# A change to a kernel

A Trainium2 kernel in raw Bass. Each change is traced through the code before it is run; then its result is given, and at the end why.

## The inputs

From the reference program:

~~~python
kernel_name = 'mk_xattn_ffn_d1_seqx_r8_4c5127'
~~~

The reference program's inputs, by name, type and shape:

~~~text
x: float32 [32, 64, 256]
ctx_2048: float32 [32, 64, 256]
L0_xattn_ln_w: float32 [256]
L0_xattn_ln_b: float32 [256]
L0_xattn_wq: float32 [2048, 256]
L0_xattn_wq_scale: float32 []
L0_xattn_q_in_scale: float32 [256]
L0_xattn_wqx: float32 [2048, 256]
L0_xattn_wqx_scale: float32 []
L0_xattn_qx_in_scale: float32 [256]
L0_xattn_wk: float32 [1024, 256]
L0_xattn_wk_scale: float32 []
L0_xattn_k_in_scale: float32 [256]
L0_xattn_wv: float32 [1024, 256]
L0_xattn_wv_scale: float32 []
L0_xattn_v_in_scale: float32 [256]
L0_xattn_w_kv_x: float32 [2048, 256]
L0_xattn_qln_w: float32 [128]
L0_xattn_qln_b: float32 [128]
L0_xattn_kln_w: float32 [128]
L0_xattn_kln_b: float32 [128]
L0_xattn_qxln_w: float32 [128]
L0_xattn_qxln_b: float32 [128]
L0_xattn_kxln_w: float32 [128]
L0_xattn_kxln_b: float32 [128]
L0_xattn_wproj: float32 [256, 4096]
L0_xattn_proj_w_scale: float32 []
L0_xattn_proj_in_scale: float32 []
L0_xattn_proj_smooth: float32 [4096]
L0_ffn_router_w: float32 [256, 8]
L0_ffn_w1: float32 [8, 256, 1024]
L0_ffn_w2: float32 [8, 512, 256]
L0_ffn_w_gate: float32 [256, 1024]
L0_ffn_w_up: float32 [256, 1024]
L0_ffn_w_down: float32 [1024, 256]
~~~

## The kernel

This version passes the check below. Parts that the changes do not touch are left out, as marked.

~~~python
from contextlib import ExitStack
import concourse.bass as bass
from concourse import mybir
F32 = mybir.dt.float32
F16 = mybir.dt.float16
BF16 = mybir.dt.bfloat16
U16 = mybir.dt.uint16
U32 = mybir.dt.uint32
I32 = mybir.dt.int32
ALU = mybir.AluOpType
ACT = mybir.ActivationFunctionType
AX = mybir.AxisListType
RADD = bass.bass_isa.ReduceOp.add
RMAX = bass.bass_isa.ReduceOp.max
P = 128
B, S, H = 32, 64, 256
T = B * S
NT = T // P
KT = H // P
D = 128
NH, G = 16, 8
HPG = NH // G
BANK = 512
HC = BANK // D
NK, NQ, NV = G // HC, NH // HC, G // HC
NN = 3
GU = 4
NG = 2 * (NK + NQ + NV)
KP = 2 * NH
EPS = 1e-5
SCALE = float(D) ** -0.5
FP8_MAX = 448.0
DOWN = 2.0 ** -8
MAGIC = 1.5 * 2.0 ** 30
EXPONENT = 0x7F800000
E, F, SF = 8, 512, 1024
FK = F // P
ET = (2 * T + E * (P - 1)) // P
TURN = 4
CODE = 8
NJ = 3 + 2 * E
PIECE = 1024
NPC = 6 + 3 * E
ROW = 2 * H + 4
XS = 2.0 ** 8
WTOP = 2.0 ** 12
CA = 2.0 ** 5
AC = CA / (WTOP * XS)
YU = 1 / (CA * WTOP)
CTOP = 2.0 ** 13
TINY = 2.0 ** -60
ROOT_UP = 2.0 ** 64
C_LNW, C_LNB, C_INS, C_HLN, C_SMOOTH, C_WS, C_PROJ = 0, 2, 4, 12, 20, 52, 56
NCOL = 58
JQ, JQX, JK, JV = 0, 1, 2, 3
HLN_Q, HLN_QX, HLN_K, HLN_KX = 0, 1, 2, 3
def build(nc, x, ctxT, cols, w_all, wprojT,
# ... lines 58 to 60 left out
    with ExitStack() as top:
        def sb(name, shape, dt, stack=top, side=None):
            return stack.enter_context(nc.sbuf_tensor(name, shape, dt, side=side))
        def bank(name, stack=top):
            return stack.enter_context(nc.psum_tensor(name, [P, BANK], F32))
        def sem(name):
            return top.enter_context(nc.semaphore(name))
# ... lines 68 to 73 left out
        xbuf = nc.dram_tensor("xbuf", [ET * P, ROW // 2], U32, kind="Internal").ap()
# ... lines 75 to 82 left out
        rowbuf = nc.dram_tensor("rowbuf", [P, NT, H], U32, kind="Internal").ap()
# ... lines 84 to 94 left out
        RING = 2
        xq_all = sb("xq", [P, RING, KT, 4, P], F16, attn)
        KB = NG // 2
# ... lines 98 to 107 left out
        names = ("share_set aT_done aTh_done aTl_done wst_in1 wst_in0 cscaled w16_in0 "
# ... lines 109 to 116 left out
                 "wsc_step wsc_done wh_done al_done x2_done us_done sg_done ah_done ys_done "
                 "gu_done ysb_done gT_done y_out gl_done ea_done eh_done eal_done ey_done gh_done esg_done "
                 "eah_done units_done unit_step x_out counts_read ctx_2048 pos_done wjob_done "
                 "wsq_done wtot_done nst_in wst_in2 x ln_step mv_done rstd_done x_in0 x_in1 x_in2 x_in3 n3_pool rw16_done row_out rows_in codes_set xg_in0 xg_in1 xg_in2 xg_in3").split()
        s = {n: sem(n) for n in names}
        def after(eng, name, count):
            if not (isinstance(count, int) and count <= 0):
                eng.wait_ge(s[name], count)
        def flat(ap):
            return ap.rearrange("p a b -> p (a b)")
        def row(ap, i):
            return flat(ap[:, bass.ds(i, 1), :])
        banks = top.enter_context(ExitStack())
        with ExitStack() as ph:
# ... lines 131 to 181 left out
            def rows16(ap):
                return ap.rearrange("p (h i) -> p h i", i=H)
            def ring(t):
                return t % RING
# ... lines 186 to 191 left out
            CTX = ((0, 1), (1, 4), (4, 8), (8, 12), (12, NT))
            def ctx_part(ap, n):
                a, b = CTX[n]
                return ap[:, a:b, :, :].rearrange("p t k c -> p (t k c)")
            def ctx_source(n):
                a, b = CTX[n]
                return cstage[:, a * KT * P:b * KT * P]
            b_w = (b_o[0], b_o[1], b_acc)
            b_sum = b_pt
            ORDER = ((0, 1, 2, 3),) * 4
            PARTS = (JK, JQ, JV, JQX)
            PAIR = ((0, 0), (0, 1), (1, 0), (1, 1), (0, 2), (0, 3), (1, 2), (1, 3))
            SLOTS = PAIR + tuple((t, r) for t in range(2, NT) for r in range(4))
            UNITS = tuple((g, n) for g in (0, 1) for n in range(8)) \
                + tuple((g, n) for group in ((2, 3, 4, 5), (0, 1, 6, 7)) for g in (2, 3) for n in group)
            PREP = 7
            ROWS = -5
            SHARED_SLOT = 57
            def group_of(g, m):
                return 8 * (g // 2) + ((g % 2) if m == 0 else 6 + g % 2 if m == 3 else 1 + 2 * (g % 2) + m)
            def is_wide(g, m):
                return g >= 2 and m in (0, 3)
            def wide_index(g, m):
                return 2 * (g - 2) + m // 3
            def group_rows(g, m):
                return w_all[group_of(g, m), :, :].rearrange("d (h i) -> d h i", i=H)
            def unit_number(g, m, k):
                return UNITS.index((g, 2 * ORDER[g].index(m) + k))
            def place16(g, m):
                if g == 0:
                    return w16[m], "w16_in%d" % m, 16
                if g == 1:
                    return v16[m], "v16_in%d" % m, 16
                n = 2 * (g - 2) + m - 1
                return w16[n], "w16_in%d" % n, 32
            def wide(ap, n):
                return ap.unsqueeze(2).to_broadcast([P, ap.shape[1], n])
            def row_slot(t, part):
                return SLOTS.index((t, 3)) + 2 + part + (1 if t == 0 and part == 2 else 0)
# ... lines 231 to 247 left out
            def store_rows(sp, t):
                sp.wait_ge(s["xn_done"], t + 1)
                sp.dma_start(rowbuf[:, t, :], xr[:, :].bitcast(U32)).then_inc(s["row_out"], 16)
# ... lines 251 to 314 left out
            def pe_scores(pe, N):
                r = SLOTS[N][1]
                pe.wait_ge(s["tev_done"], NN * N + NN)
                after(pe, "sub_done", N)
                for g in range(GU):
                    for b in range(2):
                        last = pe.matmul(b_sc[:, (g * 2 + b) * S:(g * 2 + b + 1) * S], qT[:, r % 2, g * 2 + b, :],
                                         kT[:, r % 2, g, b * S:(b + 1) * S], start=True, stop=True)
                last.then_inc(s["sc_done"], 1)
# ... lines 324 to 370 left out
            def out_sum(t):
                return b_acc[:, H:2 * H] if t == 1 else b_acc[:, 0:H]
# ... lines 373 to 389 left out
            def act_square(c):
                def step(act, N):
                    r = SLOTS[N][1]
                    m = NN * N + c
                    act.wait_ge(s["proj_done"], 4 * N + c + 1)
                    after(act, "ssq_done", m - 1)
                    act.activation(sq[:, m % 2, :], b_pj[c % 2][:, :], ACT.Square).then_inc(s["sq_done"], 1)
                return step
# ... lines 398 to 423 left out
            def act_exp(act, N):
                r = SLOTS[N][1]
                act.wait_ge(s["sub_done"], N + 1)
                act.activation(flat(prob[:, r % 2, :, :]), flat(prob[:, r % 2, :, :]), ACT.Exp, scale=SCALE)\
                    .then_inc(s["exp_done"], 1)
            def act_weight_squares(act, N):
                n = N // 2
                if N % 2 == 0 or n >= NPC:
                    return
                act.wait_ge(s["nst_in"], 16 * n + 16)
                act.activation(nst[:, :], nst[:, :], ACT.Square, accum_out=wsum[:, n:n + 1])\
                    .then_inc(s["wsq_done"], 1)
            def act_rows(act, t, part):
                if part == 1:
                    act.wait_ge(s["n3_pool"], t + 1)
                    after(act, "t3_done", t)
                    after(act, "row_out", 16 * t)
                    act.activation(xr[:, 0:H], n3, ACT.Copy, scale=XS).then_inc(s["xnh_done"], 1)
                if part == 2:
                    act.wait_ge(s["t3_done"], t + 1)
                    act.activation(xhl[:, :, :, bass.ts(t, P)], b_t[:, :, :, :], ACT.Copy).then_inc(s["xh_done"], 1)
            def act_ptev(act, N):
                r = SLOTS[N][1]
                act.wait_ge(s["pt_done"], N + 1)
                after(act, "pv_done", N - 1)
                act.activation(flat(probT[:, r % 2, :, :]), b_pt[:, :], ACT.Copy).then_inc(s["ptev_done"], 1)
            def dve_squares(c):
                def step(dve, N):
                    r = SLOTS[N][1]
                    m = NN * N + c
                    dve.wait_ge(s["sq_done"], m + 1)
                    after(dve, "rs_done", 2 * N - 2)
                    dve.tensor_reduce(ssq[:, r % 2, c, :], sq[:, m % 2, :].rearrange("p (a b) -> p a b", b=D),
                                      axis=AX.X, op=ALU.add).then_inc(s["ssq_done"], 1)
                return step
            def dve_norm(c):
                def step(dve, N):
                    r = SLOTS[N][1]
                    m = NN * N + c
                    dve.wait_ge(s["rs_done"], 2 * N + (1 if c == 0 else 2))
                    dve.wait_ge(s["raw_done"], 4 * N + c + 1)
                    after(dve, "t_done", m - NN + 1)
                    dve.tensor_tensor(nrm[:, c, :].rearrange("p (a b) -> p a b", b=D),
                                      raw[:, r % 2, c, :].rearrange("p (a b) -> p a b", b=D),
                                      wide(rstd[:, r % 2, c, :], D), ALU.mult).then_inc(s["norm_done"], 1)
                return step
            def dve_max(dve, N):
                r = SLOTS[N][1]
                sc = b_sc[:, :].rearrange("p (a b) -> p a b", b=S)
                dve.wait_ge(s["sc_done"], N + 1)
                dve.tensor_reduce(mx[:, r % 2, :], sc, axis=AX.X, op=ALU.max).then_inc(s["mx_done"], 1)
            def dve_sub(dve, N):
                r = SLOTS[N][1]
                sc = b_sc[:, :].rearrange("p (a b) -> p a b", b=S)
                dve.wait_ge(s["mx_done"], N + 1)
                after(dve, "pt_done", N - 1)
                dve.tensor_tensor(prob[:, r % 2, :, :], sc, wide(mx[:, r % 2, :], S), ALU.subtract)\
                    .then_inc(s["sub_done"], 1)
            def dve_sum(dve, N):
                r = SLOTS[N][1]
                dve.wait_ge(s["exp_done"], N + 1)
                dve.tensor_reduce(sm[:, r % 2, :], prob[:, r % 2, :, :], axis=AX.X, op=ALU.add).then_inc(s["sum_done"], 1)
            def dve_recip(dve, N):
                r = SLOTS[N][1]
                dve.wait_ge(s["sum_done"], N + 1)
                dve.reciprocal(rc[:, r % 2, :], sm[:, r % 2, :]).then_inc(s["rc_done"], 1)
            def dve_prob(dve, N):
                r = SLOTS[N][1]
                dve.wait_ge(s["rc_done"], N + 1)
                dve.tensor_tensor(prob[:, r % 2, :, :], prob[:, r % 2, :, :], wide(rc[:, r % 2, :], S), ALU.mult)\
                    .then_inc(s["pn_done"], 1)
# ... lines 495 to 504 left out
            def dve_clip(dve, N):
                r = SLOTS[N][1]
                dve.wait_ge(s["cev_done"], N + 1)
                after(dve, "po_done", N - 1)
                dve.tensor_scalar(flat(catq[:, r % 2, :, :]), flat(cat16[:, :, :]), FP8_MAX * DOWN, -FP8_MAX * DOWN,
                                  ALU.min, ALU.max).then_inc(s["clip_done"], 1)
            def dve_round(dve, N):
                dst = flat(catq[:, SLOTS[N][1] % 2, :, :]).bitcast(U16)
                dve.wait_ge(s["clip_done"], N + 1)
                dve.tensor_scalar(dst, dst, MAGIC, MAGIC, ALU.add, ALU.subtract).then_inc(s["catq_done"], 1)
            def dve_residual(dve, N):
                i, r = SLOTS[N]
                if r != 3:
                    return
                dve.wait_ge(s["po_done"], N + 1)
                xi = flat(x_sb[:, bass.ds(i, 1), :])
                dve.scalar_tensor_tensor(xi, out_sum(i), cout[:, 0:1], xi, ALU.mult, ALU.add)\
                    .then_inc(s["x1_done"], 1)
            def dve_stats(dve, N):
                i, r = SLOTS[N]
                if r == 3:
                    dve.wait_ge(s["x1_done"], i + 1)
                    after(dve, "mv3_done", i)
                    dve.bn_stats(st3[:, :], row(x_sb, i)).then_inc(s["st3_done"], 1)
            def dve_rows(dve, t, part):
                if part == 0:
                    dve.wait_ge(s["st3_done"], t + 1)
                    after(dve, "n3_pool", t)
                    dve.bn_aggr(mv3[:, :], st3[:, :]).then_inc(s["mv3_done"], 1)
                if part == 1:
                    dve.wait_ge(s["xnh_done"], t + 1)
                    dve.scalar_tensor_tensor(xr[:, H:2 * H], n3, XS, xr[:, 0:H], ALU.mult, ALU.subtract)\
                        .then_inc(s["xn_done"], 1)
            def pe_token_T(pe, t, part):
                if part:
                    return
                pe.wait_ge(s["n2_done"], t + 1)
                after(pe, "ptev_done", 4 * t - PREP + 1)
                for k in range(KT):
                    last = pe.transpose(b_pt[:, k * P:(k + 1) * P], n2[:, k * P:(k + 1) * P], ident[:, :])
                last.then_inc(s["tr_done"], 1)
            def act_token(act, t, part):
                if part:
                    return
                act.wait_ge(s["tr_done"], t + 1)
                after(act, "y_done", 4 * t)
                for k in range(KT):
                    act.activation(lnT[:, k, :], b_pt[:, k * P:(k + 1) * P], ACT.Identity,
                                   scale=col[:, C_LNW + k:C_LNW + k + 1], bias=col[:, C_LNB + k:C_LNB + k + 1])\
                        .then_inc(s["lnt_done"], 1)
            def act_token_scaled(act, t, part):
                j = PARTS[part]
                if part == 0:
                    act.wait_ge(s["lnt_done"], KT * t + KT)
                after(act, "q16_done", 4 * t + part - 1)
                for k in range(KT):
                    last = act.activation(y16[:, part % 2, k, :], lnT[:, k, :], ACT.Copy, scale=rin[:, j, k:k + 1])
                last.then_inc(s["y_done"], 1)
# ... lines 563 to 577 left out
            def dve_token_norm(dve, t, part):
                if part:
                    return
                after(dve, "tr_done", t)
                dve.tensor_scalar(n2[:, :], row(x_sb, t), mv[:, bass.ds(t, 1), 0], rstd12[:, bass.ds(t, 1)],
                                  ALU.subtract, ALU.mult).then_inc(s["n2_done"], 1)
            def dve_quantize(dve, t, part):
                M = 4 * t + part
                dst = xq_all[:, ring(t), :, PARTS[part], :]
                dve.wait_ge(s["y_done"], M + 1)
                dve.tensor_scalar(dst, y16[:, part % 2, :, :], FP8_MAX * DOWN, -FP8_MAX * DOWN, ALU.min, ALU.max)\
                    .then_inc(s["q16_done"], 1)
                dve.wait_ge(s["q16_done"], M + 1)
                bits = dst.bitcast(U16)
                dve.tensor_scalar(bits, bits, MAGIC, MAGIC, ALU.add, ALU.subtract).then_inc(s["xq_done"], 1)
# ... lines 593 to 645 left out
                def context_sums():
                    pe.wait_ge(s["csum_done"], 1)
                    pe.matmul(b_sum[:, 4:7], ones[:, :], csum[:, :], start=True, stop=True).then_inc(s["ctot_done"], 1)
                def shared_sums():
                    pe.wait_ge(s["wjob_done"], 1)
                    pe.wait_ge(s["ptev_done"], SHARED_SLOT + 1)
                    pe.matmul(b_sum[:, 0:3], ones[:, :], wjob[:, 0:3], start=True, stop=True).then_inc(s["wtot_done"], 1)
# ... lines 653 to 715 left out
                def router_squares():
                    act.wait_ge(s["rw_in"], 16)
                    act.activation(rwsq[:, :], flat(rw[:, :, :]), ACT.Square, accum_out=sqsum[:, 8:9])\
                        .then_inc(s["wsq4_done"], 1)
                def context_high(n):
                    act.wait_ge(s["wscale_done"], 2)
                    act.activation(ctx_part(ctxh, n), ctx_source(n), ACT.Copy, scale=nsc[:, 1:2]).then_inc(s["ctxh_done"], 1)
# ... lines 723 to 820 left out
                def statistics(c):
                    dve.wait_ge(s[f"x_in{c}"], 16)
                    for t in range(4 * c, 4 * c + 4):
                        after(dve, "mv_done", t - 3)
                        dve.bn_stats(st1[:, t % 4, :], x_sb[:, t, :]).then_inc(s["st_done"], 1)
                    for t in range(4 * c, 4 * c + 4):
                        dve.wait_ge(s["st_done"], t + 1)
                        dve.bn_aggr(mv[:, t, :], st1[:, t % 4, :]).then_inc(s["mv_done"], 1)
                def low(g, *units):
                    for n in units:
                        m, k = ORDER[g][n // 2], n % 2
                        gi, u = group_of(g, m), UNITS.index((g, n))
                        dve.wait_ge(s["whi_done"], u + 1)
                        dve.scalar_tensor_tensor(w_lo[gi // KB][:, k, bass.ts(gi % KB, BANK)], b_w[u % len(b_w)][:, :],
                                                 wscale[:, k, bass.ds(gi, 1)], w_hi[gi // KB][:, k, bass.ts(gi % KB, BANK)],
                                                 ALU.mult, ALU.subtract).then_inc(s["wlo_done"], 1)
                def context_scale():
                    dve.wait_ge(s["wsq4_done"], 9)
                    for n in range(2):
                        dve.tensor_reduce(csum[:, n:n + 1], sqsum[:, 4 - 4 * n:8 - 4 * n], axis=AX.X, op=ALU.add)
                    dve.tensor_copy(csum[:, 2:3], sqsum[:, 8:9]).then_inc(s["csum_done"], 1)
# ... lines 842 to 863 left out
                def router_weights():
                    dve.tensor_scalar(us[:, 4:5], npow[:, 2:3], 1 / (CTOP * XS), None, ALU.mult).then_inc(s["us_done"], 1)
                    dve.tensor_scalar(rw16[:, :, 0:E], rw[:, :, :], nsc[:, 2:3], None, ALU.mult).then_inc(s["ctx_step"], 1)
                    dve.wait_ge(s["ctx_step"], 8)
                    dve.scalar_tensor_tensor(rw16[:, :, E:2 * E], rw[:, :, :], nsc[:, 2:3], rw16[:, :, 0:E],
                                             ALU.mult, ALU.subtract).then_inc(s["rw16_done"], 1)
                def shared_scales():
                    dve.wait_ge(s["wsq_done"], 6)
                    dve.tensor_tensor(wjob[:, 0:2], wsum[:, 0:2], wsum[:, 2:4], ALU.add)
                    dve.tensor_tensor(wjob[:, 2:3], wsum[:, 4:5], wsum[:, 5:6], ALU.add).then_inc(s["wjob_done"], 1)
                def shared_scales_end():
                    dve_scale_chain(dve, 0, slice(0, 3), b_sum[:, 0:3])
                    dve.tensor_scalar(us[:, 0:1], upow[:, 0:1], 1 / (WTOP * XS), None, ALU.mult).then_inc(s["us_done"], 1)
                    dve.tensor_scalar(us[:, 1:2], ainv[:, 0:1], AC, None, ALU.mult).then_inc(s["us_done"], 1)
                    dve.tensor_tensor(us[:, 3:4], upow[:, 0:1], upow[:, 1:2], ALU.mult).then_inc(s["us_done"], 1)
                    dve.wait_ge(s["us_done"], 4)
                    dve.scalar_tensor_tensor(us[:, 2:3], us[:, 3:4], YU, upow[:, 2:3], ALU.mult, ALU.mult)\
                        .then_inc(s["us_done"], 1)
                def context_low(n):
                    dve.wait_ge(s["ctxh_done"], n + 1)
                    dve.scalar_tensor_tensor(ctx_part(ctxl, n), ctx_source(n), nsc[:, 1:2], ctx_part(ctxh, n),
                                             ALU.mult, ALU.subtract).then_inc(s["ctxl_done"], 1)
# ... lines 886 to 943 left out
                    (SHARED_SLOT - 1, "tokens"): shared_scales, (SHARED_SLOT + 1, "token norm"): shared_scales_end,
                    **tail,
                })
            def attention_gpsimd(pool):
                def load16(g, m):
                    w, name, _ = place16(g, m)
                    pool.dma_start(w, group_rows(g, m)).then_inc(s[name], 16)
                def token_rstd(c):
                    at = slice(4 * c, 4 * c + 4)
                    pool.wait_ge(s["mv_done"], 4 * c + 4)
                    pool.tensor_scalar(var12[:, at], mv[:, at, 1], 1.0 + EPS, EPS * EPS, ALU.mult, ALU.add)\
                        .then_inc(s["ln_step"], 1)
                    pool.wait_ge(s["ln_step"], c + 1)
                    pool.tensor_tensor(rstd12[:, at], var12[:, at], neghalf[:, at], ALU.pow).then_inc(s["rstd_done"], 1)
                def output_weights(r):
                    pool.wait_ge(s["ctxl_done"], r + 2)
                    n = GU * HPG
                    pool.dma_start(wproj[:, r * n:(r + 1) * n, :],
                                   wprojT.rearrange("p (k n) -> p k n", n=H)[:, r * n:(r + 1) * n, :])\
                        .then_inc(s[f"wproj_in{r}"], 16)
                pool.memset(ones[:, :], 1.0).then_inc(s["sum_ones"], 1)
                load16(0, 0)
                load16(0, 1)
                pool.memset(cmat[:, :], -1.0 / D)
                pool.memset(ident[:, :], 0.0).then_inc(s["consts"], 1)
                pool.wait_ge(s["consts"], 1)
                pool.affine_select(out=ident[:, :], in_=ident[:, :], compare_op=ALU.not_equal, fill=1.0, base=0,
                                   pattern=[[-1, P]], channel_multiplier=1)
                pool.affine_select(out=cmat[:, :], in_=cmat[:, :], compare_op=ALU.not_equal, fill=1.0 - 1.0 / D, base=0,
                                   pattern=[[-1, P]], channel_multiplier=1).then_inc(s["consts"], 1)
                pool.memset(epsc[:, :], EPS)
                pool.memset(neghalf[:, :], -0.5).then_inc(s["consts"], 1)
                load16(0, 2)
                load16(0, 3)
                pool.wait_ge(s["consts"], 3)
                token_rstd(0)
                for m in range(4):
                    load16(1, m)
                for g in (2, 3):
                    for m in (1, 2):
                        pool.wait_ge(s["wc_done"], unit_number(0, 2 * (g - 2) + m - 1, KT - 1) + 1)
                        load16(g, m)
                pool.memset(zero[:, :], 0.0).then_inc(s["zero_set"], 1)
                pool.wait_ge(s["zero_set"], 1)
                pool.iota(zero[:, 2 * H:2 * H + 2].bitcast(I32), pattern=[[0, 1]], base=T, channel_multiplier=1)\
                    .then_inc(s["zero_set"], 1)
                run_slots(pool, [(3, pool_rstd(0)), (3, pool_rstd(1)), (ROWS, pool_rows)],
                          {1: lambda: (token_rstd(1), output_weights(0)), 2: lambda: output_weights(1), 3: lambda: output_weights(2), 4: lambda: (output_weights(3), token_rstd(2), token_rstd(3))}, {})
        attn.close()
        moe = top.enter_context(ExitStack())
        pos = sb("pos", [P, 2, NT], U32, moe)
        ecode = sb("ecode", [P, -(-ET // CODE)], I32, moe)
        ehot = sb("ehot", [P, ET, E], F32, moe)
        w1h = sb("w1h", [P, E, KT * 2 * F], F16, moe)
        w1l = sb("w1l", [P, E, KT * 2 * F], F16, moe)
        w2h = sb("w2h", [P, E, FK * H], F16, moe)
        w2l = sb("w2l", [P, E, FK * H], F16, moe)
        ug, uu, uy = (sb(n, [P, ET], F32, moe) for n in ("ug", "uu", "uy"))
        x_rows = xbuf.rearrange("(t p) d -> p t d", p=P)
        with ExitStack() as ph:
            NGT = T // BANK
            NF = SF // P
            NS = NGT * NF
            FIRST = 4 * NT - 2
            JOIN = 4 * NT + 4 - FIRST
            AB = 4
            def shared_place(w):
                return w.bitcast(F32).rearrange("p (n t e) -> p n t e", t=NT, e=E)
            place0, place1, place2 = (shared_place(w) for w in (w1l[:, E - 2, :], w2h[:, E - 1, :], w2l[:, E - 1, :]))
            scan = [place0[:, n, :, :] for n in range(5)]
            where, where2, rank = (place0[:, n, :, :] for n in (5, 6, 7))
            where3 = scan[1]
            hot = [place1[:, n, :, :] for n in range(2)]
            picked = [place1[:, n, :, :] for n in (2, 3)]
            logits, both = place2[:, 0, :, :], place2[:, 1, :, :]
            before = w2l[:, E - 1, :].bitcast(F32)[:, 2 * P:3 * P]
            assert NT * E == P
            top8, idx8 = (w2h[:, E - 2, n * 2 * P:(n + 1) * 2 * P].bitcast(dt).rearrange("p (t e) -> p t e", e=E)
                          for n, dt in ((0, F32), (1, U32)))
            idxf = sb("idxf", [P, NT, 2], F32, ph)
            score = sb("score", [P, 2, NT], F32, ph)
            iota_i = sb("iota_i", [P, ET], I32, ph)
            iota_f = sb("iota_f", [P, ET], F32, ph)
            nti = sb("nti", [P, E], I32, ph)
            ntj = sb("ntj", [P, E], I32, ph)
            escan = [sb(f"escan{n}", [P, E], F32, ph) for n in range(4)]
            base = sb("base", [P, E], F32, ph)
            base2 = sb("base2", [P, E], F32, ph)
            posf = sb("posf", [P, 2, NT], F32, ph)
            eidx = sb("eidx", [P, ET], F32, ph)
            eidx7 = sb("eidx7", [P, ecode.shape[1] * CODE], F32, ph)
            codef = [sb(f"codef{n}", [P, ecode.shape[1]], F32, ph) for n in range(CODE)]
            gap = sb("gap", [P, NT], F32, ph)
            egap = sb("egap", [P, NT], F32, ph)
            den = sb("den", [P, NT], F32, ph)
            sw = [[sb(f"{n}{part}", [P, KT * SF], F16, ph, "right") for part in ("h", "l")] for n in ("gate", "up", "down")]
            stage = [sb(f"wload{n}", [P, PIECE], F32, ph, "right") for n in range(2)] + [nst]
            sg = [sb(f"sg{n}", [P, BANK], F32, ph, "right") for n in range(2)]
            a32 = [sb(f"a32{n}", [P, BANK], F32, ph, "right") for n in range(2)]
            ah = [sb(f"ah{n}", [P, BANK], F16, ph, "right") for n in range(AB)]
            al = [sb(f"al{n}", [P, BANK], F16, ph, "right") for n in range(AB)]
            xn = sb("xn", [P, NT, ROW], F16, ph, "right")
            own = xn[:, :, 2 * H:2 * H + 2].bitcast(I32)
            share = xn[:, :, 2 * H + 2:ROW].bitcast(F32)
            tmp, tmp2 = (w[:, E - 1, 0:2 * ET * E].bitcast(F32).rearrange("p (t e) -> p t e", e=E) for w in (w1h, w1l))
            up1, up1i, up2, uy0 = (w1h[:, E - 2, 2 * n * ET:2 * (n + 1) * ET].bitcast(F32) for n in range(4))
            b_g, b_u, b_y = (b_pj[0], b_tr), (b_pj[1], b_sc), b_o
            gh = [sb(f"gh{n}", [P, KT * P], F16, ph) for n in range(2)]
            gl = [sb(f"gl{n}", [P, KT * P], F16, ph) for n in range(2)]
            uys = sb("uys", [P, ET], F32, ph)
            aTh, aTl = ah[2:4], al[2:4]
            b_a = b_pt[:, :].bitcast(F16).rearrange("p (m c) -> p m c", m=2)
            b_x = b_acc[:, :].bitcast(F16)[:, 0:2 * H]
            b_ey = b_o[0][:, 0:H]
            b_rank, b_tot = (b_acc[:, n * P:(n + 1) * P] for n in range(2))
            b_wt = b_acc[:, 0:NJ - 3]
            block = ph.enter_context(nc.Block())
            PIECE_SLOTS = (6, 7, 9, 10) + tuple(range(12, 19)) + (19, 19) + tuple(range(20, 25)) + (25, 25) + tuple(range(26, 30))
            assert len(PIECE_SLOTS) == NPC - 6
            def pieces_at(n):
                return [6 + k for k in range(NPC - 6) if PIECE_SLOTS[k] == n]
            def xrow(t):
                return xn[:, t % NT, :]
            def run_slots3(eng, steps, behind):
                for N in range(JOIN, NS + 2):
                    for ahead, step, label in steps:
                        if 0 <= N + ahead < NS:
                            step(eng, (N + ahead) // NF, (N + ahead) % NF)
                        behind.get((N, label), lambda: None)()
            def piece(n):
                at = stage[n % 3][:, :], s[f"wst_in{n % 3}"], 16 * (n // 3) + 16
                if n < 4:
                    j, half = n % 2, slice(n // 2 * SF // 2, (n // 2 + 1) * SF // 2)
                    src, *came = at
                    return (src.rearrange("p (k f) -> p k f", k=KT), *came), j, \
                        *(w[:, :].rearrange("p (k f) -> p k f", k=KT)[:, :, half] for w in sw[j])
                if n < 6:
                    cols = slice((n - 4) * PIECE, (n - 3) * PIECE)
                    return at, 2, sw[2][0][:, cols], sw[2][1][:, cols]
                e, m = (n - 6) // 3, (n - 6) % 3
                if m < 2:
                    cols = slice(m * PIECE, (m + 1) * PIECE)
                    return at, 3 + 2 * e, w1h[:, e, cols], w1l[:, e, cols]
                return at, 4 + 2 * e, w2h[:, e, :], w2l[:, e, :]
            def act_piece(act, n):
                (src, came, count), j, high, low = piece(n)
                act.wait_ge(came, count)
                act.activation(high, src, ACT.Copy, scale=wsc[:, j:j + 1]).then_inc(s["wh_done"], 1)
            def dve_piece(dve, n):
                (src, came, count), j, high, low = piece(n)
                dve.wait_ge(s["wh_done"], n + 1)
                dve.scalar_tensor_tensor(low, src, wsc[:, j:j + 1], high, ALU.mult, ALU.subtract)\
                    .then_inc(s["wl_done"], 1)
            OUT_PIECES = (11, 18, 27)
            def store_group(sp, g):
                sp.wait_ge(s["x2_done"], 2 * g + 2)
                sp.dma_start(out_t[:, 4 * g:4 * g + 4, :], x_sb[:, 4 * g:4 * g + 4, :]).then_inc(s["x_out"], 16)
            @block.sync
            def _(sp):
                attention_sync(sp)
                sp.wait_ge(s["proj_done"], 4 * (4 * NT - 2))
                for n in range(NPC):
                    if n == 2:
                        sp.wait_ge(s["wsq_done"], NPC)
                    after(sp, "wl_done", n - 2)
                    sp.dma_start(stage[n % 3][:, :], ffw[n, :, :]).then_inc(s[f"wst_in{n % 3}"], 16)
                    if n == 4:
                        store_rows(sp, NT - 2)
                    if n == 6:
                        store_rows(sp, NT - 1)
                        sp.wait_ge(s["row_out"], 16 * NT)
                        sp.wait_ge(s["proj_done"], 16 * NT)
                        sp.dma_start(xn[:, :, 0:2 * H].bitcast(U32), rowbuf).then_inc(s["rows_in"], 16)
                    if n in OUT_PIECES:
                        store_group(sp, OUT_PIECES.index(n))
                sp.wait_ge(s["scattered"], 16 * 2 * NT)
                for q in range(-(-ET // TURN)):
                    if q == NT // TURN:
                        store_group(sp, NGT - 1)
                    if q >= NT // TURN:
                        sp.wait_ge(s["y_out"], 16 * (TURN * q - NT + TURN))
                    a, b = TURN * q, min(TURN * q + TURN, ET)
                    sp.dma_start(xn[:, a % NT:a % NT + b - a, :].bitcast(U32), x_rows[:, a:b, :]).then_inc(s[f"xg_in{q % 4}"], 16)
            @block.gpsimd
            def _(pool):
                attention_gpsimd(pool)
                pool.wait_ge(s["x1_done"], NT)
                pool.wait_ge(s["xn_done"], NT)
                pool.iota(own, pattern=[[P, NT], [0, 1]], base=0, channel_multiplier=1)
                pool.iota(iota_i[:, :], pattern=[[1, ET]], base=0, channel_multiplier=0).then_inc(s["iota_done"], 1)
                pool.affine_select(out=before, in_=ones[:, :], compare_op=ALU.is_gt, fill=0.0, base=0,
                                   pattern=[[1, P]], channel_multiplier=-1).then_inc(s["before_set"], 1)
                pool.wait_ge(s["before_set"], 1)
                pool.wait_ge(s["rows_in"], 16)
                pool.wait_ge(s["pos_done"], 1)
                for slot in range(2):
                    after(pool, "scattered", 16 * NT * slot)
                    pool.tensor_copy(share, score[:, slot, :].unsqueeze(2)).then_inc(s["share_set"], 1)
                    pool.wait_ge(s["share_set"], slot + 1)
                    for t in range(NT):
                        pool.wait_ge(s["gu_done"], (NT * slot + t) // 3 + 16)
                        pool.indirect_dma_start(xbuf[:, :],
                                                bass.IndirectOffsetOnAxis(ap=pos[:, slot, t:t + 1], axis=0),
                                                xn[:, t, :].bitcast(U32), None).then_inc(s["scattered"], 16)
                pool.wait_ge(s["scattered"], 16 * 2 * NT)
                pool.wait_ge(s["x_out"], 16 * NGT)
                for t in range(ET):
                    pool.wait_ge(s["ysb_done"], t + 1)
                    after(pool, "y_out", 16 * t)
                    pool.indirect_dma_start(out[:, :], bass.IndirectOffsetOnAxis(ap=xrow(t)[:, 2 * H:2 * H + 2].bitcast(I32), axis=0),
                                            xrow(t)[:, 0:2 * H].bitcast(F32), None, compute_op=ALU.add).then_inc(s["y_out"], 16)
                pool.wait_ge(s["y_out"], 16 * ET)
            @block.tensor
            def _(pe):
                def gather_T(t):
                    if t % TURN == 0:
                        pe.wait_ge(s[f"xg_in{t // TURN % 4}"], 16 * (t // NT + 1))
                    after(pe, "gl_done", t)
                    for k in range(2 * KT):
                        last = pe.transpose(b_x[:, k * P:(k + 1) * P], xrow(t)[:, k * P:(k + 1) * P], ident16[:, :])
                    last.then_inc(s["gT_done"], 1)
                def first(t, e):
                    n = t % 2
                    pe.wait_ge(s["gl_done"], t + 1)
                    if t < 2:
                        pe.wait_ge(s["a_done"], NS - 1 + t)
                    after(pe, "ea_done", t - 1)
                    for k in range(KT):
                        for m, (xx, w) in enumerate(((gh, w1h), (gh, w1l), (gl, w1h))):
                            for c, o in enumerate((b_g[n], b_u[n])):
                                at = k * 2 * F + c * F
                                last = pe.matmul(o[:, :], xx[n][:, k * P:(k + 1) * P],
                                                 w[:, bass.ds(e, 1), at:at + F].rearrange("p a b -> p (a b)"),
                                                 start=(k == 0 and m == 0), stop=(k == KT - 1 and m == 2))
                    last.then_inc(s["eh_done"], 1)
                def product_T(t):
                    n = t % 2
                    pe.wait_ge(s["eal_done"], t + 1)
                    after(pe, "aTl_done", t)
                    for m, a in enumerate((ah, al)):
                        for c in range(FK):
                            last = pe.transpose(b_a[:, m, c * P:(c + 1) * P], a[n][:, c * P:(c + 1) * P], ident16[:, :])
                    last.then_inc(s["aT_done"], 1)
                def second(t, e):
                    n = t % 2
                    pe.wait_ge(s["aTl_done"], t + 1)
                    if t == 0:
                        pe.wait_ge(s["x2_done"], 2 * NGT)
                    after(pe, "ysb_done", t)
                    for c in range(FK):
                        for m, (a, w) in enumerate(((aTh, w2h), (aTh, w2l), (aTl, w2h))):
                            last = pe.matmul(b_ey, a[n][:, c * P:(c + 1) * P],
                                             w[:, bass.ds(e, 1), c * H:(c + 1) * H].rearrange("p a b -> p (a b)"),
                                             start=(c == 0 and m == 0), stop=(c == FK - 1 and m == 2))
                    last.then_inc(s["ey_done"], 1)
                codes = []
                def load_codes():
                    pe.wait_ge(s["codes_set"], 1)
                    held = [pe.alloc_register(f"code{n}") for n in range(ecode.shape[1])]
                    pe.reg_load(held, ecode[0:1, :])
                    codes.extend(bass.RuntimeValue.of_register_unchecked(reg, min_val=0, max_val=E ** CODE - 1) for reg in held)
                def expert(t):
                    reg = pe.alloc_register(f"expert{t}")
                    pe.reg_mov(reg, codes[t // CODE] // E ** (t % CODE) % E)
                    return bass.RuntimeValue.of_register_unchecked(reg, min_val=0, max_val=E - 1)
                def gather(t):
                    return lambda: gather_T(t)
                es = []
                def begin():
                    es.extend((expert(0), expert(1), expert(2)))
                    gather_T(1)
                    first(0, es[0])
                def begin_end():
                    gather_T(2)
                    first(1, es[1])
                    product_T(0)
                def ranks():
                    pe.wait_ge(s["both_done"], 1)
                    pe.wait_ge(s["before_set"], 1)
                    pe.matmul(b_rank, before, both.rearrange("p a b -> p (a b)"), start=True, stop=True)
                    pe.matmul(b_tot, ones[:, :], both.rearrange("p a b -> p (a b)"), start=True, stop=True)\
                        .then_inc(s["rank_done"], 1)
                def up_part(c, g, f):
                    n = NF * g + f
                    w, b = ((sw[0], b_g), (sw[1], b_u))[c]
                    for k in range(KT):
                        for m, (part, xx) in enumerate(((0, xh), (0, xl), (1, xh))):
                            last = pe.matmul(b[f % 2][:, :], w[part][:, k * SF + f * P:k * SF + (f + 1) * P],
                                             xx[:, k, g * BANK:(g + 1) * BANK],
                                             start=(k == 0 and m == 0), stop=(k == KT - 1 and m == 2))
                    if c:
                        last.then_inc(s["gu_done"], 1)
                def up(pe, g, f):
                    n = NF * g + f
                    if f == 0:
                        pe.wait_ge(s["xh_done"], 4 * g + 4)
                    after(pe, "a_done", n - 1)
                    up_part(0, g, f)
                    up_part(1, g, f)
                def first_gate(n):
                    def run():
                        if n == 0:
                            pe.wait_ge(s["xh_done"], 4)
                            pe.wait_ge(s["raw_done"], 16 * NT)
                        if n == 1:
                            pe.wait_ge(s["tev_done"], NN * 4 * NT)
                        pe.wait_ge(s["wl_done"], 2 if n < 4 else 4)
                        after(pe, "a_done", n - 1)
                        up_part(0, 0, n)
                    return run
                def first_up(n):
                    def run():
                        if n == 1:
                            pe.wait_ge(s["sub_done"], 4 * NT)
                        up_part(1, 0, n)
                    return run
                def down(pe, g, f):
                    n = NF * g + f
                    pe.wait_ge(s["al_done"], n + 1)
                    if n == 0:
                        pe.wait_ge(s["wl_done"], 5)
                        pe.wait_ge(s["cev_done"], 4 * NT)
                    if n == 4:
                        pe.wait_ge(s["wl_done"], 6)
                    if f == 0:
                        after(pe, "x2_done", 2 * g)
                    for t in range(4):
                        for m, (a, part) in enumerate(((ah, 0), (ah, 1), (al, 0))):
                            last = pe.matmul(b_y[t // 2][:, t % 2 * H:(t % 2 + 1) * H], a[f % AB][:, t * P:(t + 1) * P],
                                             sw[2][part][:, f * H:(f + 1) * H],
                                             start=(f == 0 and m == 0 and t % 2 == 0), stop=(f == NF - 1 and m == 2),
                                             skip_group_check=True)
                    last.then_inc(s["ys_done"], 1)
                def downs(*steps):
                    def run():
                        for n in steps:
                            down(pe, 0, n)
                    return run
                def expert_sums():
                    pe.wait_ge(s["wjob_done"], 2)
                    pe.wait_ge(s["x1_done"], NT)
                    pe.matmul(b_wt, ones[:, :], wjob[:, 3:NJ], start=True, stop=True).then_inc(s["wtot_done"], 1)
                def last_routes():
                    pe_route(pe, NT - 2)
                    pe_route(pe, NT - 1)
                tail = {}
                for n in range(JOIN + 1):
                    tail[FIRST - 1 + n, "project 0"] = first_gate(n)
                    tail[FIRST - 1 + n, "project 1"] = first_up(n)
                tail[FIRST + 3, "project 3"] = downs(0)
                tail[FIRST + 4, "first transposes"] = expert_sums
                tail[FIRST + 4, "project 3"] = downs(1, 2)
                tail[FIRST + 5, "project 3"] = downs(3, 4)
                attention_tensor(pe, tail)
                run_slots3(pe, [(1, up, "up"), (-1, down, "down")], {
                    (6, "up"): last_routes, (10, "up"): ranks, (20, "up"): load_codes,
                    (31, "up"): gather(0), (31, "down"): begin, (32, "down"): begin_end,
                })
                for t in range(ET):
                    if t + 2 < ET:
                        first(t + 2, es[t + 2])
                    if t + 3 < ET:
                        gather_T(t + 3)
                        es.append(expert(t + 3))
                    second(t, es[t])
                    if t + 1 < ET:
                        product_T(t + 1)
            @block.scalar
            def _(act):
                def high_x(t):
                    n = t % 2
                    act.wait_ge(s["gT_done"], t + 1)
                    after(act, "eh_done", t - 1)
                    act.activation(gh[n][:, :], b_x[:, 0:H], ACT.Copy).then_inc(s["gh_done"], 1)
                def gate_x(t):
                    n = t % 2
                    act.wait_ge(s["eh_done"], t + 1)
                    act.activation(sg[n][:, :], b_g[n][:, :], ACT.Silu, scale=ug[:, t:t + 1])\
                        .then_inc(s["esg_done"], 1)
                def split(t):
                    n = t % 2
                    act.wait_ge(s["ea_done"], t + 1)
                    after(act, "aT_done", t - 1)
                    act.activation(ah[n][:, :], a32[n][:, :], ACT.Copy).then_inc(s["eah_done"], 1)
                def high_T(t):
                    n = t % 2
                    act.wait_ge(s["aT_done"], t + 1)
                    after(act, "ey_done", t - 1)
                    act.activation(aTh[n][:, :], b_a[:, 0, :], ACT.Copy).then_inc(s["aTh_done"], 1)
                def output(t):
                    act.wait_ge(s["ey_done"], t + 1)
                    act.activation(xrow(t)[:, 0:2 * H].bitcast(F32), b_ey, ACT.Copy, scale=uys[:, t:t + 1])\
                        .then_inc(s["ysb_done"], 1)
                def begin():
                    act.wait_ge(s["units_done"], 1)
                    high_x(1)
                    gate_x(0)
                    split(0)
                    high_x(2)
                    gate_x(1)
                    split(1)
                    high_T(0)
                def gap_exp():
                    act.wait_ge(s["gap_done"], 1)
                    act.activation(egap[:, :], gap[:, :], ACT.Exp, scale=us[:, 4:5]).then_inc(s["egap_done"], 1)
                def gate(act, g, f):
                    n = NF * g + f
                    act.wait_ge(s["gu_done"], n + 1)
                    after(act, "a_done", n - 1)
                    act.activation(sg[f % 2][:, :], b_g[f % 2][:, :], ACT.Silu, scale=us[:, 0:1]).then_inc(s["sg_done"], 1)
                def weights(act, g, f):
                    for n in pieces_at(NF * g + f):
                        act_piece(act, n)
                def high(act, g, f):
                    n = NF * g + f
                    act.wait_ge(s["a_done"], n + 1)
                    after(act, "ys_done", n - AB + 1)
                    act.activation(ah[f % AB][:, :], a32[f % 2][:, :], ACT.Copy).then_inc(s["ah_done"], 1)
                def units_known():
                    act.wait_ge(s["us_done"], 5)
                def shared(n):
                    def run():
                        if n == 0:
                            act.wait_ge(s["wsc_done"], 1)
                        act_piece(act, n)
                    return run
# ... lines 1370 to 1393 left out
                def link(ins):
                    steps[0] += 1
                    ins.then_inc(s["route_step"], 1)
                    dve.wait_ge(s["route_step"], steps[0])
                def expert_scales():
                    dve.wait_ge(s["wsq_done"], NPC)
                    dve.tensor_tensor(wjob[:, 3:NJ:2], wsum[:, 6:NPC:3], wsum[:, 7:NPC:3], ALU.add)
                    dve.tensor_copy(wjob[:, 4:NJ:2], wsum[:, 8:NPC:3]).then_inc(s["wjob_done"], 1)
                def expert_scales_end():
                    dve_scale_chain(dve, 1, slice(3, NJ), b_wt)
                def shared(n):
                    return lambda: dve_piece(dve, n)
# ... lines 1406 to 1415 left out
                def indices():
                    for t in range(NT):
                        last = dve.max_index(idx8[:, t, :], top8[:, t, :], logits[:, t, :])
                    link(last)
# ... lines 1420 to 1429 left out
                def scores():
                    dve.wait_ge(s["egap_done"], 1)
                    link(dve.tensor_scalar(den[:, :], egap[:, :], 1.0, None, ALU.add))
                    link(dve.reciprocal(score[:, 0, :], den[:, :]))
                    dve.tensor_tensor(score[:, 1, :], score[:, 0, :], egap[:, :], ALU.mult)
                def counts():
                    dve.wait_ge(s["rank_done"], 1)
                    dve.tensor_copy(scan[0], b_tot.rearrange("p (a b) -> p a b", b=E))
                    link(dve.tensor_copy(rank, b_rank.rearrange("p (a b) -> p a b", b=E)))
                def tile_scans():
                    for n, d in enumerate((1, 2, 4, 8)):
                        a, b = scan[n], scan[n + 1]
                        dve.tensor_copy(b[:, 0:d, :], a[:, 0:d, :])
                        link(dve.tensor_tensor(b[:, d:NT, :], a[:, d:NT, :], a[:, 0:NT - d, :], ALU.add))
# ... lines 1444 to 1464 left out
                def tiles():
                    past = ehot
                    link(dve.tensor_tensor(past[:, :, :], iota_f[:, :].unsqueeze(2).to_broadcast([P, ET, E]),
                                           escan[3][:, :].unsqueeze(1).to_broadcast([P, ET, E]), ALU.is_ge))
                    link(dve.tensor_reduce(eidx[:, :], past[:, :, :], axis=AX.X, op=ALU.add))
                    dve.memset(eidx7[:, ET:ecode.shape[1] * CODE], 0.0)
                    link(dve.tensor_scalar(eidx7[:, 0:ET], eidx[:, :], float(E - 1), None, ALU.min))
                def codes():
                    def digit(n):
                        return eidx7[:, n:ecode.shape[1] * CODE:CODE]
# ... lines 1475 to 1481 left out
                def expert_units():
                    for n, tm in ((3, tmp), (4, tmp2)):
                        pw = upow[:, n:3 + 2 * E:2].unsqueeze(1).to_broadcast([P, ET, E])
                        dve.tensor_tensor(tm, ehot[:, :, :], pw, ALU.mult).then_inc(s["unit_step"], 1)
                    dve.wait_ge(s["unit_step"], 2)
                    dve.tensor_reduce(up1, tmp, axis=AX.X, op=ALU.add).then_inc(s["unit_step"], 1)
                    dve.tensor_reduce(up2, tmp2, axis=AX.X, op=ALU.add).then_inc(s["unit_step"], 1)
# ... lines 1489 to 1497 left out
                def low(dve, g, f):
                    n = NF * g + f
                    dve.wait_ge(s["ah_done"], n + 1)
                    dve.scalar_tensor_tensor(al[f % AB][:, :], a32[f % 2][:, :], 1.0, ah[f % AB][:, :],
                                             ALU.mult, ALU.subtract).then_inc(s["al_done"], 1)
                def product(dve, g, f):
                    n = NF * g + f
                    dve.wait_ge(s["sg_done"], n + 1)
                    after(dve, "al_done", n - 1)
                    dve.scalar_tensor_tensor(a32[f % 2][:, :], b_u[f % 2][:, :], us[:, 1:2], sg[f % 2][:, :],
                                             ALU.mult, ALU.mult).then_inc(s["a_done"], 1)
                def weights_low(dve, g, f):
                    for n in pieces_at(NF * g + f):
                        dve_piece(dve, n)
                def low_x(t):
                    n = t % 2
                    dve.wait_ge(s["gh_done"], t + 1)
                    dve.tensor_copy(gl[n][:, :], b_x[:, H:2 * H]).then_inc(s["gl_done"], 1)
                    dve.tensor_tensor(uys[:, t:t + 1], uy[:, t:t + 1],
                                      xrow(t)[:, 2 * H + 2:ROW].bitcast(F32), ALU.mult)
                def product_x(t):
                    n = t % 2
                    dve.wait_ge(s["esg_done"], t + 1)
                    after(dve, "eal_done", t - 1)
                    dve.scalar_tensor_tensor(a32[n][:, :], b_u[n][:, :], uu[:, t:t + 1], sg[n][:, :],
                                             ALU.mult, ALU.mult).then_inc(s["ea_done"], 1)
                def split(t):
                    n = t % 2
                    dve.wait_ge(s["eah_done"], t + 1)
                    dve.scalar_tensor_tensor(al[n][:, :], a32[n][:, :], 1.0, ah[n][:, :], ALU.mult, ALU.subtract)\
                        .then_inc(s["eal_done"], 1)
                def low_T(t):
                    n = t % 2
                    dve.wait_ge(s["aTh_done"], t + 1)
                    dve.tensor_copy(aTl[n][:, :], b_a[:, 1, :]).then_inc(s["aTl_done"], 1)
                def first_low():
                    dve.wait_ge(s["units_done"], 1)
                    low_x(0)
                def begin():
                    low_x(1)
                    product_x(0)
                def begin_end():
                    split(0)
                    low_x(2)
                    product_x(1)
                    split(1)
                    low_T(0)
                def outputs(dve, g, f):
                    if f == NF - 1:
                        dve.wait_ge(s["ys_done"], NF * g + NF)
                        for t in range(2):
                            xi = x_sb[:, 4 * g + 2 * t:4 * g + 2 * t + 2, :].rearrange("p a d -> p (a d)")
                            dve.scalar_tensor_tensor(xi, b_y[t][:, :], us[:, 2:3], xi, ALU.mult, ALU.add)\
                                .then_inc(s["x2_done"], 1)
                def counts_and_scans():
                    counts()
                    tile_scans()
# ... lines 1555 to 1582 left out
def kernel(**inputs):
# ... lines 1584 to 1586 left out
    def tr(a):
        return np.ascontiguousarray(np.asarray(a).T)
    def columns(name):
        return np.asarray(inputs[name]).reshape(-1, P).T
    def scalar(name):
        return np.broadcast_to(np.asarray(inputs[name]).reshape(1, 1), (P, 1))
# ... lines 1593 to 1611 left out
    def pieces(w):
        return w.reshape(-1, PIECE // w.shape[1], P, w.shape[1]).transpose(0, 2, 1, 3).reshape(-1, P, PIECE)
    def halves(w):
        return w.reshape(KT, P, 2, SF // 2).transpose(2, 1, 0, 3).reshape(2, P, PIECE)
# ... lines 1616 to 1620 left out
    args = [nc.dram_tensor(f"in_{n}", v.shape, mybir.dt.from_np(v.dtype), kind="ExternalInput").ap()
            for n, v in arrays.items()]
    out = nc.dram_tensor("out_0", (T + P, H), F32, kind="ExternalOutput").ap()
# ... lines 1624 to 1627 left out
~~~

## The check

Each version is built for the chip and then run in the instruction-level simulator with its race detector on. The run must end, and the outputs must be finite and agree with the reference within bounds. A version can fail by a data race, a semaphore race, a deadlock, NaN or inf, wrong values, a read of memory that it has not written, or a refusal by the build. The simulator fills memory that was never written with NaN and refuses most reads of bytes that still belong to an earlier tile. The race detector takes semaphore waits and drains, with what follows from them, as order. Queue order serves between TensorE's matmuls and transposes, except in the row-tile case below; on another engine it does not order a compute instruction's write after an earlier compute instruction's read, whatever the distance. It also counts as data races, when nothing orders them, two engines on one PSUM bank and 32-partition quadrant, reads included; two matmuls from different row tiles of one tiling mode into one bank and quadrant; and two Pool instructions in which different Q7 cores both read or both write the same 16 partitions, the cores being counted from each operand's start partition. A wait on an engine's compute instruction covers its earlier compute instructions. Most reads of SBUF or PSUM bytes last written under another tensor's name are refused, padding included.

## Change 1, to the kernel above

~~~diff
--- before.py
+++ after.py
@@ -1141,17 +1141,20 @@
                     pool.tensor_copy(share, score[:, slot, :].unsqueeze(2)).then_inc(s["share_set"], 1)
                     pool.wait_ge(s["share_set"], slot + 1)
                     for t in range(NT):
-                        pool.wait_ge(s["gu_done"], (NT * slot + t) // 3 + 16)
+                        pool.wait_ge(s["gu_done"], (NT * slot + t) // 2 + 14)
                         pool.indirect_dma_start(xbuf[:, :],
                                                 bass.IndirectOffsetOnAxis(ap=pos[:, slot, t:t + 1], axis=0),
                                                 xn[:, t, :].bitcast(U32), None).then_inc(s["scattered"], 16)
                 pool.wait_ge(s["scattered"], 16 * 2 * NT)
+                pool.drain()
                 pool.wait_ge(s["x_out"], 16 * NGT)
                 for t in range(ET):
                     pool.wait_ge(s["ysb_done"], t + 1)
                     after(pool, "y_out", 16 * t)
                     pool.indirect_dma_start(out[:, :], bass.IndirectOffsetOnAxis(ap=xrow(t)[:, 2 * H:2 * H + 2].bitcast(I32), axis=0),
                                             xrow(t)[:, 0:2 * H].bitcast(F32), None, compute_op=ALU.add).then_inc(s["y_out"], 16)
+                    if t < NT:
+                        pool.drain()
                 pool.wait_ge(s["y_out"], 16 * ET)
             @block.tensor
             def _(pe):
~~~

### Trace

1. Hunks, in order.
 (a) The scatter loop's threshold on `gu_done` goes from `(NT * slot + t) // 3 + 16` to `(NT * slot + t) // 2 + 14`. The DMA under it writes `xbuf`, reads `pos` and `xn`, and increments `scattered`.
 (b) A `pool.drain()` is added after the full `scattered` wait and before the `x_out` wait.
 (c) A `pool.drain()` is added after each output DMA with `t < NT`. It names no buffer and no semaphore.

2. Constants: T = 2048, NT = 16, NGT = 4, NF = 8, NS = 32, ET = (4096 + 1016) // 128 = 39. FIRST = 62, JOIN = 6.

3. Can the new threshold exceed what `gu_done` reaches? `last.then_inc(s["gu_done"], 1)` fires once per `up_part(1, ...)`. The tail gives n = 0..6 through `first_up(n)`, and `run_slots3` starts at N = 6 with ahead 1, giving n = 7..31, so the total is 32. New values: slot 0 t = 0 gives 14, t = 8 gives 18, t = 15 gives 21; slot 1 t = 0 gives 22, t = 8 gives 26, t = 15 gives 15 + 14 = 29. Since 29 ≤ 32, every threshold is reachable by count.

4. Does any of the first 29 up steps depend on the scatter? `up(28)` waits `a_done` 27, which comes from DVE `product`, which waits `sg_done` from ACT `gate`, which waits `gu_done`. That loop stays within the shared FFN. PE's `load_codes` at (20, "up") waits `codes_set`, which is not a scatter output. The first PE wait on scattered data is `gather(0)` at (31, "up"), for `xg_in0`; `up(31)` was issued at N = 30, so all 32 increments precede that wait in the queue. The `down` steps wait `al_done`, `wl_done`, `cev_done` and `x2_done`.

5. The sync queue also feeds these steps. Its piece loop (n to 29) waits `wl_done` n - 2, and at pieces 11, 18 and 27 it waits `x2_done` 2, 4 and 6. `sp.wait_ge(s["scattered"], 16 * 2 * NT)` stands after all pieces, so no weight load sits behind the scatter. Parts of DVE's and ACT's schedule (`marks`, `codes`, `expert_scans`, `weights`) are left out; no printed DVE or ACT step waits on `scattered`. No cycle appears.

6. Slot 0 may now begin at 14 rather than 16. Did the old 16 order any operand of the DMA? `xn[:, :, 0:512]` is loaded from `rowbuf`, covered by `pool.wait_ge(s["rows_in"], 16)`. `own` is written by the Pool iota, earlier than the share copy, and the wait `share_set >= slot + 1` covers earlier Pool instructions. `pos` is covered by `pos_done`; its writer is in left-out lines, but the wait on it stands before the loop and is unchanged. `score` is read by the share copy, which precedes the first `gu_done` wait in both versions, so slot 0 never leaned on 16.

7. Slot 1 could have leaned on the threshold passed last in slot 0. Old: 15 // 3 + 16 = 21. New: 15 // 2 + 14 = 21. The second share copy therefore has the same `gu_done` floor, and also `after(pool, "scattered", 256)`, which covers the sixteen DMAs still reading the old `share`. Its reuse of `xn` is closed by that wait.

8. The scatter's destination: who else accesses `xbuf`? Printed code reads it through `x_rows` only after `scattered` reaches 512, with each of 32 DMAs giving 16. Slots in one tensor are distinct by `pos`; the timing change does not alter indices. Earlier start creates no new overlap.

9. Drain (b): its neighbours are two waits. Everything on Pool before it has already landed, by `scattered` 512. It holds the queue only until Pool is idle, so the `x_out` wait follows. `x_out` 64 needs `store_group(3)`, issued by sync at q = 4 before its first `y_out` wait. Thus no cycle forms between sync and Pool.

10. Drain (c) runs for t = 0..15. At t = 0, `ysb_done` 1, DMA, drain; at t = 1, `ysb_done` 2 and `y_out` 16; at t = 15 the last drain; t = 16 to 38 have none. Could a drain stop sync's refill? At q = 4 sync waits `y_out` 16 · 4 = 64, met by DMAs t = 0..3, each already issued before its own drain. The PSUM page of the Trainium skill says drain waits for the engine to go fully idle; nothing issued on Pool there waits on a later Pool instruction. Accumulation order into `out` is still fixed by `after(pool, "y_out", 16 * t)`.

11. Semaphore side: `gu_done` is incremented only by PE matmuls in one stream, and drains add no increment. Values are unchanged, since only timing moved.

12. Weighing: no fault found. The riskiest new access is the scatter from `xn` at `gu_done` 14, closed by `rows_in`, `pos_done` and `share_set`; the larger late threshold, 29, is closed by 32 up steps that precede any use of scattered rows. The forecast is a pass, with small doubt over the left-out DVE schedule.

Verdict before the run: it passes the check (chance of passing: 94 in 100).

### Result

The version passed the check. It also gave the right result on a Trainium2 chip.

## Why change 1 passed

A near version failed with a semaphore race:

~~~text
SemaphoreRace: Pool (I-1738) increments semaphore 214:y_out from 64 to 80 and is not ordered after SP (I-247)'s wait for it >= 64, which can be met by Pool (I-1722) (incremented it to 16), Pool (I-1726) (incremented it to 32), Pool (I-1730) (incremented it to 48), Pool (I-1734) (incremented it to 64) and also by Pool (I-1726) (incremented it to 32), Pool (I-1730) (incremented it to 48), Pool (I-1734) (incremented it to 64) and this update: on hardware the wait may pass after either.
~~~

From that version to this one:

~~~diff
--- before.py
+++ after.py
@@ -1142,15 +1142,18 @@
                     pool.wait_ge(s["share_set"], slot + 1)
                     for t in range(NT):
-                        pool.wait_ge(s["gu_done"], (NT * slot + t) // 3 + 16)
+                        pool.wait_ge(s["gu_done"], (NT * slot + t) // 2 + 14)
                         pool.indirect_dma_start(xbuf[:, :],
                                                 bass.IndirectOffsetOnAxis(ap=pos[:, slot, t:t + 1], axis=0),
                                                 xn[:, t, :].bitcast(U32), None).then_inc(s["scattered"], 16)
                 pool.wait_ge(s["scattered"], 16 * 2 * NT)
+                pool.drain()
                 pool.wait_ge(s["x_out"], 16 * NGT)
                 for t in range(ET):
                     pool.wait_ge(s["ysb_done"], t + 1)
-                    pass
+                    after(pool, "y_out", 16 * t)
                     pool.indirect_dma_start(out[:, :], bass.IndirectOffsetOnAxis(ap=xrow(t)[:, 2 * H:2 * H + 2].bitcast(I32), axis=0),
                                             xrow(t)[:, 0:2 * H].bitcast(F32), None, compute_op=ALU.add).then_inc(s["y_out"], 16)
+                    if t < NT:
+                        pool.drain()
                 pool.wait_ge(s["y_out"], 16 * ET)
             @block.tensor
~~~

The place most easily broken is the output loop, where sync refills `xn` on `y_out` while Pool keeps adding to the same semaphore. The line that keeps it right is `after(pool, "y_out", 16 * t)`: before DMA t is issued, all 16 * t earlier increments have arrived. So sync's `pool`-driven level 64 can be met only by the first four output DMAs; the fifth is issued after 64 is reached.

The near version has `pass` there. Its message names exactly that: the update from 64 to 80 is not ordered after SP's wait for >= 64, which the second, third and fourth updates together with this one could also meet. The rule, from the message, is that one wait must not be satisfiable by different sets of increments. The DMA page supports the hazard: DMAs in flight sharing one semaphore can fill each other's count, since each engine posts its own part.

The change does not touch the `after` line relative to the passing kernel; it keeps it. The added drains and the new scatter threshold, whose largest value is 15 + 14 = 29 of 32 increments, create no cycle. Whether the drains alone would replace the line is not run.

The trace in hindsight. The forecast was right. Step 10 came nearest to the deciding point, quoting `after(pool, "y_out", 16 * t)`, but used it for accumulation order into `out`; step 11 closed the semaphore side on "Values are unchanged" and never tested whether a later DMA could meet sync's wait for 64. Recount: thresholds 14, 18, 21, 22, 26, 29; 7 + 25 = 32 up steps; 32 DMAs of 16 give 512; ET = 39. Steps 5, 6 and 12 leaned on left-out lines, as they said. The pass settles the doubt over the unseen schedule for this version.

To carry over. When a loop of DMAs increments one semaphore that another queue waits on at intermediate levels, check that each DMA that such a wait does not count is issued only after that wait has passed or after the increments that it counts have arrived, as the per-trip wait ensures here.
